# A change to a kernel

A Trainium2 kernel in Tile. Each change is traced through the code before it is run; then its result is given, and at the end why.

## The inputs

From the reference program:

~~~python
kernel_name = 'mk_gnn_ffn_d4_gnn_r16_d9afd5'
~~~

The reference program's inputs, by name, type and shape:

~~~text
x: float32 [625, 512]
src: int32 [20000]
dst: int32 [20000]
edge_type_32: int32 [20000]
edge_weight: float32 [20000]
edge_weight1: float32 [20000, 1]
L0_gnn_weight: float32 [8, 512, 512]
L0_gnn_bias: float32 [512]
L0_ffn_Wg: float32 [512, 16]
L0_ffn_bg: float32 [16]
L0_ffn_We: float32 [16, 512, 512]
L0_ffn_be: float32 [16, 512]
L1_gnn_W_conv: float32 [512, 128]
L1_gnn_b_conv: float32 [128]
L1_gnn_W_lin: float32 [128, 512]
L1_gnn_b_lin: float32 [512]
L1_ffn_gate_weight: float32 [1, 512, 8]
L1_ffn_experts: float32 [8, 512, 512]
L2_gnn_bases: float32 [8, 512, 512]
L2_gnn_w_comp: float32 [32, 8]
L2_gnn_h_bias: float32 [512]
L2_ffn_W_ih: float32 [4, 2048, 512]
L2_ffn_W_hh: float32 [4, 2048, 512]
L2_ffn_b_ih: float32 [4, 2048]
L2_ffn_b_hh: float32 [4, 2048]
L2_ffn_W_sel: float32 [4, 1536]
L2_ffn_b_sel: float32 [4]
L3_gnn_W1: float32 [512, 1024]
L3_gnn_att_src1: float32 [4, 256]
L3_gnn_att_dst1: float32 [4, 256]
L3_gnn_b1: float32 [1024]
L3_gnn_W2: float32 [1024, 1024]
L3_gnn_att_src2: float32 [4, 256]
L3_gnn_att_dst2: float32 [4, 256]
L3_gnn_b2: float32 [1024]
L3_gnn_fcW: float32 [1024, 512]
L3_gnn_fcb: float32 [512]
L3_ffn_r_w1: float32 [512, 128]
L3_ffn_r_b1: float32 [128]
L3_ffn_r_w2: float32 [128, 3]
L3_ffn_r_b2: float32 [3]
L3_ffn_wq0: float32 [512, 512]
L3_ffn_wk0: float32 [512, 512]
L3_ffn_wv0: float32 [512, 512]
L3_ffn_wo0: float32 [512, 512]
L3_ffn_wq1: float32 [512, 512]
L3_ffn_wk1: float32 [512, 256]
L3_ffn_wv1: float32 [512, 256]
L3_ffn_wo1: float32 [512, 512]
L3_ffn_wq2: float32 [512, 512]
L3_ffn_wk2: float32 [512, 64]
L3_ffn_wv2: float32 [512, 64]
L3_ffn_wo2: float32 [512, 512]
~~~

## The kernel

This version passes the check below. Parts that the changes do not touch are left out, as marked.

~~~python
from contextlib import ExitStack
import concourse.bass as bass
import concourse.tile as tile
from concourse import mybir
from concourse._compat import with_exitstack
from concourse.masks import make_identity
F32 = mybir.dt.float32
F16 = mybir.dt.float16
BF16 = mybir.dt.bfloat16
I32 = mybir.dt.int32
U32 = mybir.dt.uint32
AF = mybir.ActivationFunctionType
ALU = mybir.AluOpType
AX = mybir.AxisListType
PSUM = bass.MemoryType.PSUM
DRAM = bass.MemoryType.DRAM
N = 625
D = 512
E = 20000
P = 125
NT = N // P
DC = D // 128
EC = E // P
SPLIT = ((0, 512), (512, N))
class _Kernel:
    def __init__(self, tc, a, out):
        self.tc, self.nc, self.a, self.out = tc, tc.nc, a, out
    def row_bcast(self, ap, n, parts=P):
        return bass.AP(tensor=ap.tensor, offset=ap.offset, ap=[[0, parts], [1, n]])
    def layer_norm(self, pool):
        nc, x = self.nc, self.x
        st = pool.tile([P, NT, 6], F32, name="ln_st")
        mv = pool.tile([P, NT, 2], F32, name="ln_mv")
        rs = pool.tile([P, NT], F32, name="ln_rs")
        xn = pool.tile([P, NT, D], F32, name="ln_x")
# ... lines 36 to 46 left out
    def transpose_nodes(self, src, dst, psum):
        nc = self.nc
        for t in range(NT):
            ps = psum.tile([128, DC, P], F32, name="tr_ps")
            for c in range(DC):
                nc.tensor.transpose(ps[:, c, :], src[:, t, c * 128 : (c + 1) * 128], self.ident[:P, :P])
            nc.vector.tensor_copy(dst[:, :, t * P : (t + 1) * P], ps)
    def setup(self, ctx):
        tc, nc, a = self.tc, self.nc, self.a
        const = self.const = ctx.enter_context(tc.tile_pool(name="const", bufs=1))
        self.dram = ctx.enter_context(tc.tile_pool(name="dram", bufs=1, space=DRAM))
        self.x = const.tile([P, NT, D], F32, name="x")
        nc.sync.dma_start(self.x, a["x"].rearrange("(t p) c -> p t c", p=P))
        self.ident = const.tile([128, 128], F32, name="ident")
        make_identity(nc, self.ident)
        self.eps = const.tile([P, 1], F32, name="eps")
        nc.vector.memset(self.eps, 1e-5)
        self.ones = const.tile([128, 128], F32, name="ones")
        nc.vector.memset(self.ones, 1.0)
        self.iota = const.tile([P, N], F16, name="iota")
        nc.gpsimd.iota(self.iota, pattern=[[1, N]], base=0, channel_multiplier=0,
                       allow_small_or_imprecise_dtypes=True)
        self.node = const.tile([P, NT], F32, name="node")
# ... lines 70 to 72 left out
    def graph(self):
        tc, nc, a, const = self.tc, self.nc, self.a, self.const
        def edges(name, key, dtype):
            e = const.tile([P, EC], dtype, name=name)
            nc.sync.dma_start(e, a[key].rearrange("(p c) -> p c", p=P))
            return e
# ... lines 79 to 83 left out
        self.src = const.tile([P, EC], F32, name="src_f")
        self.dst = const.tile([P, EC], F32, name="dst_f")
        nc.vector.tensor_copy(self.src, self.src_i)
        nc.vector.tensor_copy(self.dst, dst_i)
        self.count = const.tile([P, NT, N], F32, name="count")
        self.deg_w = const.tile([P, NT], F32, name="deg_w")
        with tc.tile_pool(name="graph", bufs=1) as pool, tc.tile_pool(
            name="onehot", bufs=4
        ) as oh, tc.tile_pool(name="graph_ps", bufs=1, space=PSUM) as psum:
            w3 = pool.tile([P, EC, 3], BF16, name="w3")
            rest = pool.tile([P, EC], F32, name="w_rest")
# ... lines 95 to 99 left out
            R = N - 512
            main = [psum.tile([P, 512], F32, name=f"cnt{t}") for t in range(NT)]
            side = [psum.tile([P, 512], F32, name=f"cnt_side{i}") for i in range(2)]
# ... lines 103 to 106 left out
            for c in range(EC):
                s1 = oh.tile([P, N], BF16, name="src_1h")
                d1 = oh.tile([P, N], BF16, name="dst_1h")
# ... lines 110 to 123 left out
    def gather_sum(self, table, width, index, weight, finish):
        tc, nc = self.tc, self.nc
        with tc.tile_pool(name="gather", bufs=6) as gp, tc.tile_pool(
            name="wonehot", bufs=4
        ) as oh, tc.tile_pool(name="gather_ps", bufs=1, space=PSUM) as psum:
            acc = [psum.tile([P, 512], F32, name=f"acc{t}") for t in range(NT)]
            for c in range(EC):
                m = gp.tile([P, width], F32, name="msg")
                nc.gpsimd.indirect_dma_start(
                    out=m, out_offset=None, in_=table,
                    in_offset=bass.IndirectOffsetOnAxis(ap=index[:, c : c + 1], axis=0),
                )
                w1 = oh.tile([P, N], F32, name="dst_w")
                nc.vector.tensor_scalar(w1, self.iota, self.dst[:, c : c + 1], weight[:, c : c + 1],
                                        op0=ALU.is_equal, op1=ALU.mult)
                for t in range(NT):
                    nc.tensor.matmul(acc[t][:, :width], w1[:, t * P : (t + 1) * P], m,
                                     start=c == 0, stop=c == EC - 1)
            for t in range(NT):
                finish(t, acc[t][:, :width])
    def bias_row(self, pool, key, name="bias"):
        b = pool.tile([P, D], F32, name=name)
        self.nc.sync.dma_start(b, self.row_bcast(self.a[key], D))
        return b
    def inv_sqrt(self, pool, deg, name):
        nc = self.nc
        shape = list(deg.shape)
        r = pool.tile(shape, F32, name=name)
        pos = pool.tile(shape, F32, name=name + "_pos")
        nc.vector.tensor_scalar(r, deg, 1e-30, None, op0=ALU.max)
        nc.scalar.activation(r, r, AF.Sqrt)
        nc.vector.reciprocal(r, r)
        nc.vector.tensor_scalar(pos, deg, 0.0, None, op0=ALU.is_gt)
        nc.vector.tensor_mul(r, r, pos)
        return r
    def store(self):
        self.nc.sync.dma_start(self.out.rearrange("(t p) c -> p t c", p=P), self.x)
    def l0_gnn(self):
        tc, nc, a, x = self.tc, self.nc, self.a, self.x
        K = 8
        with ExitStack() as ctx:
            pool = ctx.enter_context(tc.tile_pool(name="ch", bufs=1))
            wp = ctx.enter_context(tc.tile_pool(name="ch_w", bufs=2))
            tp = ctx.enter_context(tc.tile_pool(name="ch_t", bufs=3))
            xn = self.layer_norm(pool)
            bias = self.bias_row(pool, "L0_gnn_bias")
            lap = pool.tile([P, NT, N], F32, name="lap")
            with tc.tile_pool(name="ch_deg", bufs=1) as dp, tc.tile_pool(
                name="ch_deg_ps", bufs=1, space=PSUM
            ) as psum:
                col = psum.tile([P, NT], F32, name="deg_col")
                row = psum.tile([P, 1024], F32, name="deg_row")
# ... lines 176 to 191 left out
            psum = ctx.enter_context(tc.tile_pool(name="ch_ps", bufs=1, space=PSUM))
            acc = [psum.tile([P, D], F32, name=f"ch_acc{t}") for t in range(NT)]
            prev, cur = None, xn
            for k in range(K):
                w = wp.tile([128, DC, D], F32, name="ch_wk")
                nc.sync.dma_start(w, a["L0_gnn_weight"][k].rearrange("(c p) o -> p c o", p=128))
                if k:
                    nxt = tp.tile([P, NT, D], F32, name="ch_x")
                    for t in range(NT):
                        ps = psum.tile([P, D], F32, name="ch_l", bufs=2)
# ... lines 202 to 211 left out
                xT = wp.tile([128, DC, N], F32, name="ch_xT")
                for t in range(NT):
                    ps = psum.tile([128, DC, P], F32, name="ch_tr")
# ... lines 215 to 225 left out
    def l0_ffn(self):
        tc, nc, a, x = self.tc, self.nc, self.a, self.x
        NE = 16
        with tc.tile_pool(name="sw", bufs=1) as pool, tc.tile_pool(
            name="sw_ps", bufs=2, space=PSUM
        ) as psum, tc.tile_pool(name="sw_ps1", bufs=1, space=PSUM) as ps1:
            wg = pool.tile([128, DC, NE], F32, name="wg")
            nc.sync.dma_start(wg, a["L0_ffn_Wg"].rearrange("(c p) e -> p c e", p=128))
            bg = pool.tile([1, NE], F32, name="bg")
            nc.sync.dma_start(bg, a["L0_ffn_bg"].rearrange("(o e) -> o e", o=1))
            xn = self.layer_norm(pool)
            mean = pool.tile([128, DC], F32, name="mean")
            pm = ps1.tile([128, DC], F32, name="mean_ps")
# ... lines 239 to 243 left out
            pl = ps1.tile([1, NE], F32, name="gate_ps")
            for c in range(DC):
                nc.tensor.matmul(pl, mean[:, c : c + 1], wg[:, c, :], start=c == 0, stop=c == DC - 1)
            sc = pool.tile([1, NE], F32, name="scores")
            st = pool.tile([1, 4], F32, name="sm")
# ... lines 249 to 253 left out
            mx = pool.tile([1, 8], F32, name="mx")
            ix = pool.tile([1, 8], U32, name="ix")
            nc.vector.max_with_indices(mx, ix, sc)
            e = nc.sync.value_load(ix[0:1, 0:1], min_val=0, max_val=NE - 1)
            w = pool.tile([128, DC, D], F32, name="we")
# ... lines 259 to 261 left out
            b = pool.tile([1, D], F32, name="be")
            nc.sync.dma_start(b, a["L0_ffn_be"][bass.ds(e, 1), :])
            pg = ps1.tile([P, 1], F32, name="gate_col")
            nc.tensor.matmul(pg, self.ones[:1, :P], mx[:, 0:1], start=True, stop=True)
            gate = pool.tile([P, 1], F32, name="gate")
            nc.vector.tensor_copy(gate, pg)
            xT = pool.tile([128, DC, N], F32, name="xT")
            self.transpose_nodes(xn, xT, psum)
            for t in range(NT):
                ps = psum.tile([P, D], F32, name="y_ps")
# ... lines 272 to 277 left out
    def l1_gnn(self):
        tc, nc, a, x = self.tc, self.nc, self.a, self.x
        H = 128
        with tc.tile_pool(name="gc", bufs=1) as pool:
            wc = pool.tile([128, DC, H], F32, name="wc")
            nc.sync.dma_start(wc, a["L1_gnn_W_conv"].rearrange("(c p) h -> p c h", p=128))
            wl = pool.tile([H, D], F32, name="wl")
            nc.sync.dma_start(wl, a["L1_gnn_W_lin"])
            bc = pool.tile([P, H], F32, name="bc")
            nc.sync.dma_start(bc, self.row_bcast(a["L1_gnn_b_conv"], H))
            bias = self.bias_row(pool, "L1_gnn_b_lin")
            table = self.dram.tile([N, H], F32, name="conv_table")
            xn = self.layer_norm(pool)
            deg = pool.tile([P, NT], F32, name="deg")
            nc.vector.tensor_scalar_add(deg, self.deg_w, 1.0)
            dinv = self.inv_sqrt(pool, deg, "dinv")
            h = pool.tile([P, NT, H], F32, name="h")
            agg = pool.tile([P, NT, H], F32, name="agg")
            with tc.tile_pool(name="gc_ps", bufs=2, space=PSUM) as psum:
                xT = pool.tile([128, DC, N], F32, name="xT")
                self.transpose_nodes(xn, xT, psum)
                for t in range(NT):
                    ps = psum.tile([P, H], F32, name="h_ps")
# ... lines 301 to 304 left out
            nc.sync.dma_start(table.rearrange("(t p) h -> p t h", p=P), h)
            def finish(t, ps):
                nc.vector.tensor_add(agg[:, t, :], ps, h[:, t, :])
                nc.vector.scalar_tensor_tensor(agg[:, t, :], agg[:, t, :], dinv[:, t : t + 1], bc,
                                               op0=ALU.mult, op1=ALU.add)
            self.gather_sum(table, H, self.src_i, self.ew, finish)
            with tc.tile_pool(name="gc_ps2", bufs=2, space=PSUM) as psum, tc.tile_pool(
                name="gc2", bufs=2
            ) as p2:
                for t in range(NT):
                    pt = psum.tile([H, P], F32, name="aggT_ps")
                    nc.tensor.transpose(pt, agg[:, t, :], self.ident[:P, :P])
                    aT = p2.tile([H, P], F32, name="aggT")
                    nc.scalar.copy(aT, pt)
                    ps = psum.tile([P, D], F32, name="lin_ps")
# ... lines 320 to 322 left out
    def l1_ffn(self):
        tc, nc, a, x = self.tc, self.nc, self.a, self.x
        NE, ITERS = 8, 8
        M = N // NE
        with ExitStack() as ctx:
            pool = ctx.enter_context(tc.tile_pool(name="ec", bufs=1))
            p2 = ctx.enter_context(tc.tile_pool(name="ec2", bufs=2))
            psum = ctx.enter_context(tc.tile_pool(name="ec_ps", bufs=2, space=PSUM))
            gw = pool.tile([128, DC, NE], F32, name="gw")
            nc.sync.dma_start(gw, a["L1_ffn_gate_weight"].rearrange("h (c p) e -> p (h c) e", p=128))
            xn = self.layer_norm(pool)
            xT = pool.tile([128, DC, N], F32, name="xT")
            self.transpose_nodes(xn, xT, psum)
            g = pool.tile([P, NT, NE], F32, name="gates")
            for t in range(NT):
                ps = psum.tile([P, NE], F32, name="small_ps")
# ... lines 339 to 342 left out
            for _ in range(ITERS):
                ps = psum.tile([P, NE], F32, name="small_ps")
                for t in range(NT):
                    nc.tensor.matmul(ps, self.ones[:P, :P], g[:, t, :], start=t == 0, stop=t == NT - 1)
                rc = p2.tile([P, NE], F32, name="rc")
                nc.vector.reciprocal(rc, ps)
                nc.vector.tensor_mul(g, g, rc[:, None, :].to_broadcast([P, NT, NE]))
                rr = p2.tile([P, NT], F32, name="rr")
# ... lines 351 to 353 left out
            before = pool.tile([P, NT, N], BF16, name="before")
# ... lines 355 to 357 left out
            gt = pool.tile([P, NT, NE], F32, name="greater")
            eq = pool.tile([P, NT, NE], F32, name="equal")
            scratch = pool.tile([P, N], BF16, name="scratch")
            for e in range(NE):
                pr = psum.tile([P, 1024], F32, name="row_ps", bufs=1)
# ... lines 363 to 366 left out
                row = p2.tile([P, N], F32, name="row")
# ... lines 368 to 376 left out
            sel = pool.tile([P, NT, NE], F32, name="sel")
            nc.vector.tensor_scalar(sel, gt, float(M), None, op0=ALU.is_lt)
            free = pool.tile([P, NT, NE], F32, name="free")
# ... lines 380 to 384 left out
            for e in range(NE):
                w = p2.tile([128, DC, D], F32, name="expert")
                nc.sync.dma_start(w, a["L1_ffn_experts"][e].rearrange("(c p) o -> p c o", p=128))
                for t in range(NT):
                    ps = psum.tile([P, D], F32, name="y_ps")
# ... lines 390 to 392 left out
                    nc.vector.scalar_tensor_tensor(x[:, t, :], ps, sel[:, t, e : e + 1], x[:, t, :],
                                                   op0=ALU.mult, op1=ALU.add)
    def l2_gnn(self):
        tc, nc, a, x = self.tc, self.nc, self.a, self.x
        R, NB = 32, 8
        table = self.dram.tile([R * N, D], F32, name="rel_table")
        with tc.tile_pool(name="rg", bufs=1) as pool, tc.tile_pool(name="rg2", bufs=2) as p2:
            bases = pool.tile([128, NB, DC, D], F32, name="bases")
            for b in range(NB):
                nc.sync.dma_start(bases[:, b], a["L2_gnn_bases"][b].rearrange("(c p) o -> p c o", p=128))
            wc = pool.tile([128, R, NB], F32, name="w_comp")
# ... lines 404 to 407 left out
            with tc.tile_pool(name="rg_ps", bufs=2, space=PSUM) as psum:
                xn = self.layer_norm(pool)
                xT = pool.tile([128, DC, N], F32, name="xT")
                self.transpose_nodes(xn, xT, psum)
                for r in range(R):
                    w = p2.tile([128, DC, D], F32, name="w_rel")
                    nc.scalar.activation(w, bases[:, 0], AF.Copy, scale=wc[:, r, 0:1])
                    wf = w.rearrange("p c o -> p (c o)")
                    for b in range(1, NB):
                        nc.vector.scalar_tensor_tensor(
                            wf, bases[:, b].rearrange("p c o -> p (c o)"), wc[:, r, b : b + 1], wf,
                            op0=ALU.mult, op1=ALU.add,
                        )
                    h = p2.tile([P, NT, D], F32, name="h_rel")
                    for t in range(NT):
                        ps = psum.tile([P, D], F32, name="h_ps")
                        for c in range(DC):
                            nc.tensor.matmul(ps, xT[:, c, t * P : (t + 1) * P], w[:, c, :],
                                             start=c == 0, stop=c == DC - 1)
                        nc.scalar.copy(h[:, t, :], ps)
                    nc.sync.dma_start(
                        table[r * N : (r + 1) * N, :].rearrange("(t p) o -> p t o", p=P), h
                    )
        with tc.tile_pool(name="rs", bufs=1) as pool:
            bias = self.bias_row(pool, "L2_gnn_h_bias")
            row = pool.tile([P, EC], F32, name="row_f")
            idx = pool.tile([P, EC], I32, name="row_i")
            nc.vector.tensor_copy(row, self.type_i)
            nc.vector.scalar_tensor_tensor(row, row, float(N), self.src, op0=ALU.mult, op1=ALU.add)
            nc.vector.tensor_copy(idx, row)
            def finish(t, ps):
                nc.vector.tensor_add(x[:, t, :], x[:, t, :], bias)
                nc.vector.tensor_add(x[:, t, :], ps, x[:, t, :])
            self.gather_sum(table, D, idx, self.ew1, finish)
    def l2_ffn(self):
        tc, nc, a, x = self.tc, self.nc, self.a, self.x
        S, G, B = 4, 8192, 16
        with ExitStack() as ctx:
            wpool = ctx.enter_context(tc.tile_pool(name="whh", bufs=1))
            whh = wpool.tile([128, S, DC, DC, D], F32, name="whh")
            for s in range(S):
                nc.sync.dma_start(
                    whh[:, s].rearrange("p k j n -> p k (j n)"),
                    a["L2_ffn_W_hh"][s].rearrange("k p n -> p k n"),
                )
            wsel = wpool.tile([128, 3 * DC, S], F32, name="wsel")
            nc.sync.dma_start(wsel, a["L2_ffn_W_sel"].rearrange("(k p) s -> p k s", p=128))
            gx = self.dram.tile([N, G], F32, name="gx")
            hs = self.dram.tile([N, D], F32, name="hs")
            xl = self.dram.tile([N, S], F32, name="xl")
            with ExitStack() as gin:
                pool = gin.enter_context(tc.tile_pool(name="gin", bufs=1))
                psum = gin.enter_context(tc.tile_pool(name="gin_ps", bufs=2, space=PSUM))
                xT = pool.tile([128, DC, N], F32, name="xT")
                with tc.tile_pool(name="gin_ln", bufs=1) as lp:
                    self.transpose_nodes(self.layer_norm(lp), xT, psum)
                p2 = gin.enter_context(tc.tile_pool(name="gin2", bufs=2))
                bsel = pool.tile([P, S], F32, name="bsel")
                nc.sync.dma_start(bsel, self.row_bcast(a["L2_ffn_b_sel"], S))
                xls = pool.tile([P, NT, S], F32, name="xls")
                for t in range(NT):
                    ps = psum.tile([P, S], F32, name="xl_ps")
                    for k in range(DC):
                        nc.tensor.matmul(ps, xT[:, k, t * P : (t + 1) * P], wsel[:, 2 * DC + k, :],
                                         start=k == 0, stop=k == DC - 1)
                    nc.vector.tensor_add(xls[:, t, :], ps, bsel)
                nc.sync.dma_start(xl.rearrange("(t p) s -> p t s", p=P), xls)
                wih = a["L2_ffn_W_ih"].rearrange("(k p) g -> p k g", p=128)
                for c in range(G // D):
                    cs = slice(c * D, (c + 1) * D)
                    w = p2.tile([128, DC, D], F32, name="wih")
                    nc.sync.dma_start(w, wih[:, :, cs])
                    b1 = p2.tile([P, D], F32, name="bih")
                    b2 = p2.tile([P, D], F32, name="bhh")
                    nc.scalar.dma_start(b1, self.row_bcast(a["L2_ffn_b_ih"][cs], D))
                    nc.scalar.dma_start(b2, self.row_bcast(a["L2_ffn_b_hh"][cs], D))
                    nc.gpsimd.tensor_add(b1, b1, b2)
                    for t in range(NT):
                        ps = psum.tile([P, D], F32, name="gx_ps")
                        o = p2.tile([P, D], F32, name="gxo", bufs=4)
                        for k in range(DC):
                            nc.tensor.matmul(ps, xT[:, k, t * P : (t + 1) * P], w[:, k, :],
                                             start=k == 0, stop=k == DC - 1)
                        nc.vector.tensor_add(o, ps, b1)
                        nc.sync.dma_start(gx[t * P : (t + 1) * P, cs], o)
            st = ctx.enter_context(tc.tile_pool(name="cell", bufs=1))
            wk = ctx.enter_context(tc.tile_pool(name="cellw", bufs=2))
            psum = ctx.enter_context(tc.tile_pool(name="cell_ps", bufs=2, space=PSUM))
            cT = st.tile([DC, 128], F32, name="c_state")
            hcT = st.tile([128, 2 * DC], F32, name="hc_T")
            hz = st.tile([128, DC, DC * DC], F32, name="h_spread")
            lg = st.tile([1, 8], F32, name="logits")
            nc.vector.memset(hz, 0.0)
            nc.vector.memset(lg, -3.0e38)
            def cell(gates, h, first=False):
                sg = wk.tile([DC, 3, 128], F32, name="sg")
                tg = wk.tile([DC, 128], F32, name="tg")
                nc.scalar.activation(sg, gates[:, 0 : 3 * 128], AF.Sigmoid)
                nc.scalar.activation(tg, gates[:, 3 * 128 :], AF.Tanh)
                if first:
                    nc.vector.tensor_mul(cT, sg[:, 0, :], tg)
                else:
                    ig = wk.tile([DC, 128], F32, name="ig")
                    nc.vector.tensor_mul(cT, cT, sg[:, 1, :])
                    nc.vector.tensor_mul(ig, sg[:, 0, :], tg)
                    nc.vector.tensor_add(cT, cT, ig)
                tcn = wk.tile([DC, 128], F32, name="tcn")
                nc.scalar.activation(tcn, cT, AF.Tanh)
                nc.vector.tensor_mul(h, sg[:, 2, :], tcn)
                ps = psum.tile([128, 2 * DC], F32, name="hc_ps")
                nc.tensor.transpose(ps[:, DC:], cT, self.ident[:DC, :DC])
                nc.tensor.transpose(ps[:, :DC], h, self.ident[:DC, :DC])
                nc.vector.tensor_copy(hcT, ps)
                nc.vector.tensor_copy(
                    hz[:, :, 0 : DC * DC : DC + 1],
                    ps[:, :DC, None].to_broadcast([128, DC, DC]),
                )
            g0 = st.tile([DC, 2, 256], F32, name="g0")
            h0 = st.tile([DC, 128], F32, name="h0")
            nc.sync.dma_start(
                g0, gx[0, :].rearrange("(q j s n) -> s j q n", q=2, j=DC, s=S)[0]
            )
            cell(g0.rearrange("j q n -> j (q n)"), h0, first=True)
            nc.sync.dma_start(hs[0, :].rearrange("(j n) -> j n", j=DC), h0)
            gx_rows = gx.rearrange("t (r n) -> (t r) n", r=8)
            xl_flat = xl.rearrange("(o t) s -> o (t s)", o=1)
            with tc.For_i(0, (N - 1) // B) as i:
                gxb = wk.tile([128, S, 256], F32, name="gxb")
                nc.sync.dma_start(
                    gxb.rearrange("p s n -> p (s n)"), gx_rows[bass.ds(i * (8 * B) + 8, 8 * B), :]
                )
                xlb = wk.tile([1, B, S], F32, name="xlb")
                nc.sync.dma_start(
                    xlb.rearrange("o t s -> o (t s)"), xl_flat[:, bass.ds(i * (S * B) + S, S * B)]
                )
                hb = wk.tile([DC, B, 128], F32, name="hb")
                for t in range(B):
                    pl = psum.tile([1, S], F32, name="lg_ps")
                    for k in range(2 * DC):
                        nc.tensor.matmul(pl, hcT[:, k : k + 1], wsel[:, k, :],
                                         start=k == 0, stop=k == 2 * DC - 1)
                    nc.vector.tensor_add(lg[:, :S], pl, xlb[:, t, :])
                    mx = wk.tile([1, 8], F32, name="mx")
                    ix = wk.tile([1, 8], U32, name="ix")
                    nc.vector.max_with_indices(mx, ix, lg)
                    s = nc.tensor.value_load(ix[0:1, 0:1], min_val=0, max_val=S - 1)
                    pg = psum.tile([DC, D], F32, name="gate_ps")
                    for k in range(DC):
                        for j in range(DC):
                            nc.tensor.matmul(
                                pg, hz[:, k, j * DC : (j + 1) * DC],
                                whh[:, bass.ds(s, 1), k, j, :].rearrange("p o n -> p (o n)"),
                                start=k == 0 and j == 0, stop=False,
                            )
                    for q in range(2):
                        nc.tensor.matmul(
                            pg[:, q * 256 : (q + 1) * 256],
                            self.ident[:, t * 8 + q * DC : t * 8 + (q + 1) * DC],
                            gxb[:, bass.ds(s, 1), :].rearrange("p o n -> p (o n)"),
                            start=False, stop=q == 1,
                        )
                    cell(pg, hb[:, t, :])
                nc.sync.dma_start(
                    hs[bass.ds(i * B + 1, B), :].rearrange("t (j n) -> j t n", j=DC), hb
                )
            for t in range(NT):
                hsb = wk.tile([P, D], F32, name="hsb")
                nc.sync.dma_start(hsb, hs[t * P : (t + 1) * P, :])
                nc.vector.tensor_add(x[:, t, :], x[:, t, :], hsb)
    def l3_gnn(self):
        tc, nc, a, x = self.tc, self.nc, self.a, self.x
        HEADS, HID = 4, 256
        HC = HEADS * HID
        with ExitStack() as ctx:
            pool = ctx.enter_context(tc.tile_pool(name="ga", bufs=1))
            p2 = ctx.enter_context(tc.tile_pool(name="ga2", bufs=2))
            xn = self.layer_norm(pool)
            cnt = pool.tile([P, NT, N], F32, name="cnt_loops")
            neg = pool.tile([P, NT, N], F32, name="neg")
            for t in range(NT):
                nc.vector.scalar_tensor_tensor(cnt[:, t, :], self.iota, self.node[:, t : t + 1],
                                               self.count[:, t, :], op0=ALU.is_equal, op1=ALU.add)
                nc.vector.tensor_scalar(neg[:, t, :], cnt[:, t, :], 0.0, -1e30, op0=ALU.is_equal,
                                        op1=ALU.mult)
            fT = pool.tile([128, HC // 128, N], F32, name="fT")
            with tc.tile_pool(name="ga_tr", bufs=2, space=PSUM) as psum:
                self.transpose_nodes(xn, fT[:, :DC, :], psum)
            def layer(n, kc):
                h = pool.tile([P, NT, HC], F32, name="h")
                att = pool.tile([P, 2, HC], F32, name="att")
                nc.sync.dma_start(att[:, 0, :], self.row_bcast(a[f"L3_gnn_att_src{n}"], HC))
                nc.sync.dma_start(att[:, 1, :], self.row_bcast(a[f"L3_gnn_att_dst{n}"], HC))
                b = pool.tile([128, HC // 128], F32, name="b")
                nc.sync.dma_start(b, a[f"L3_gnn_b{n}"].rearrange("(c p) -> p c", p=128))
                al = pool.tile([P, 2, HEADS, NT], F32, name="al")
                scr = pool.tile([P, HID], F32, name="scr")
                wsrc = a[f"L3_gnn_W{n}"].rearrange("(c p) o -> p c o", p=128)
                with tc.tile_pool(name="ga_h", bufs=2, space=PSUM) as psum:
                    for lo in range(0, HC, 512):
                        w = p2.tile([128, 8, 512], F32, name="w")
                        nc.sync.dma_start(w[:, :kc], wsrc[:, :, lo : lo + 512])
                        for t in range(NT):
                            ps = psum.tile([P, 512], F32, name="h_ps")
                            for c in range(kc):
                                nc.tensor.matmul(ps, fT[:, c, t * P : (t + 1) * P], w[:, c, :],
                                                 start=c == 0, stop=c == kc - 1)
                            nc.scalar.copy(h[:, t, lo : lo + 512], ps)
                for t in range(NT):
                    for hd in range(HEADS):
                        for s in range(2):
                            cs = slice(hd * HID, (hd + 1) * HID)
                            nc.vector.scalar_tensor_tensor(
                                scr, h[:, t, cs], 1.0, att[:, s, cs], op0=ALU.mult, op1=ALU.mult,
                                accum_out=al[:, s, hd, t : t + 1],
                            )
                with tc.tile_pool(name="ga_ps", bufs=2, space=PSUM) as psum:
                    for hd in range(HEADS):
                        attention(h, al, b, hd, psum)
            def attention(h, al, b, hd, psum):
                pr = psum.tile([P, 1024], F32, name="blk_ps")
                for t in range(NT):
                    o = t * P if t < 4 else 512
                    nc.tensor.transpose(pr[:, o : o + P],
                                        al[:, 0, hd, t : t + 1].to_broadcast([P, P]),
                                        self.ident[:P, :P])
                row = p2.tile([P, N], F32, name="row")
                nc.scalar.copy(row[:, : 4 * P], pr[:, : 4 * P])
                nc.scalar.copy(row[:, 4 * P :], pr[:, 512 : 512 + P])
                m = p2.tile([P, NT], F32, name="m")
                sm = p2.tile([P, NT], F32, name="sm")
                ad = al[:, 1, hd, :]
                pT = p2.tile([P, NT, N], F32, name="pT", bufs=1)
                z = p2.tile([P, NT, N], F32, name="z", bufs=1)
# ... lines 641 to 657 left out
                for c in range(HID // 128):
                    cc = hd * (HID // 128) + c
                    ps = psum.tile([128, 1024], F32, name="o_ps")
# ... lines 661 to 668 left out
            with tc.tile_pool(name="ga_fc", bufs=2, space=PSUM) as psum:
                w = p2.tile([128, 8, 512], F32, name="w")
                nc.sync.dma_start(w, a["L3_gnn_fcW"].rearrange("(c p) o -> p c o", p=128))
                for t in range(NT):
                    ps = psum.tile([P, D], F32, name="fc_ps")
# ... lines 674 to 678 left out
    def transpose_square(self, src, dst, t, psum):
        nc = self.nc
        ps = psum.tile([P, 1024], F32, name="blk_ps")
        for k in range(NT):
            o = k * P if k < 4 else 512
            nc.tensor.transpose(ps[:, o : o + P], src[:, k * P : (k + 1) * P], self.ident[:P, :P])
        ts = slice(t * P, (t + 1) * P)
        nc.scalar.copy(dst[:, :4, ts], ps[:, : 4 * P].rearrange("p (k q) -> p k q", q=P))
        nc.vector.tensor_copy(dst[:, 4, ts], ps[:, 512 : 512 + P])
    def l3_ffn(self):
        tc, nc, a, x = self.tc, self.nc, self.a, self.x
        HEADS, DK, NO, RH = 8, 64, 3, 128
        with ExitStack() as ctx:
            pool = ctx.enter_context(tc.tile_pool(name="at", bufs=1))
            p2 = ctx.enter_context(tc.tile_pool(name="at2", bufs=2))
            r1 = pool.tile([128, DC, RH], F32, name="r1")
            nc.sync.dma_start(r1, a["L3_ffn_r_w1"].rearrange("(c p) h -> p c h", p=128))
            rb1 = pool.tile([RH, 1], F32, name="rb1")
            nc.sync.dma_start(rb1, a["L3_ffn_r_b1"].rearrange("(p o) -> p o", o=1))
            r2 = pool.tile([RH, NO], F32, name="r2")
            nc.sync.dma_start(r2, a["L3_ffn_r_w2"])
            rb2 = pool.tile([1, NO], F32, name="rb2")
            nc.sync.dma_start(rb2, a["L3_ffn_r_b2"].rearrange("(o e) -> o e", o=1))
            xn = self.layer_norm(pool)
            xT = pool.tile([128, DC, N], F32, name="xT")
            mean = pool.tile([128, DC], F32, name="mean")
            hid = pool.tile([RH, 1], F32, name="hid")
            sc = pool.tile([1, 8], F32, name="scores")
            st = pool.tile([1, 4], F32, name="sm")
            mx = pool.tile([1, 8], F32, name="mx")
            ix = pool.tile([1, 8], U32, name="ix")
            with tc.tile_pool(name="at_ps0", bufs=1, space=PSUM) as ps1:
                self.transpose_nodes(xn, xT, ps1)
                pm = ps1.tile([128, DC], F32, name="mean_ps")
# ... lines 713 to 717 left out
                ph = ps1.tile([RH, 1], F32, name="hid_ps")
# ... lines 719 to 721 left out
                pl = ps1.tile([1, NO], F32, name="lg_ps")
# ... lines 723 to 733 left out
            for name in ("wq", "wk", "wv", "wo"):
                w = pool.tile([128, DC, D], F32, name=name)
# ... lines 736 to 740 left out
            qT = pool.tile([128, DC, N], F32, name="qT")
            kT = pool.tile([128, DC, N], F32, name="kT")
            v = pool.tile([P, NT, D], F32, name="v")
            oT = pool.tile([128, DC, N], F32, name="oT")
            psum = ctx.enter_context(tc.tile_pool(name="at_ps", bufs=2, space=PSUM))
            for dst, w in ((qT, wq), (kT, wk)):
                for m in range(DC):
                    ps = psum.tile([128, 1024], F32, name="big_ps")
# ... lines 749 to 753 left out
            for t in range(NT):
                ps = psum.tile([P, 1024], F32, name="big_ps")
# ... lines 756 to 760 left out
            for hd in range(HEADS):
                rows, m = slice((hd % 2) * DK, (hd % 2 + 1) * DK), hd // 2
                pT = p2.tile([P, NT, N], F32, name="pT")
                for t in range(NT):
                    ps = psum.tile([P, 1024], F32, name="big_ps")
# ... lines 766 to 768 left out
                    sm = p2.tile([P, 4], F32, name="smx")
                    nc.vector.tensor_reduce(sm[:, 0:1], ps[:, :N], axis=AX.X, op=ALU.max)
                    nc.vector.tensor_scalar_mul(sm[:, 1:2], sm[:, 0:1], -scale)
                    p = p2.tile([P, N], F32, name="p")
# ... lines 773 to 777 left out
                ps = psum.tile([128, 1024], F32, name="big_ps")
# ... lines 779 to 783 left out
            for t in range(NT):
                ps = psum.tile([P, 1024], F32, name="big_ps")
# ... lines 786 to 789 left out
_STAGES = ("l0_gnn", "l0_ffn", "l1_gnn", "l1_ffn", "l2_gnn", "l2_ffn", "l3_gnn", "l3_ffn")
@with_exitstack
def kernel_body(ctx: ExitStack, tc, a, out):
    k = _Kernel(tc, a, out)
    k.setup(ctx)
    for stage in _STAGES:
        getattr(k, stage)()
    k.store()
def _layouts(a):
    import numpy as np
    a = {k: np.asarray(v) for k, v in a.items()}
# ... lines 801 to 810 left out
        sets = []
# ... lines 812 to 820 left out
def kernel(**inputs):
# ... lines 822 to 825 left out
    for name, v in _layouts(inputs).items():
        arrays[f"in_{name}"] = v
        aps[name] = nc.dram_tensor(
            f"in_{name}", v.shape, mybir.dt.from_np(v.dtype), kind="ExternalInput"
        ).ap()
    out = nc.dram_tensor("out", (N, D), F32, kind="ExternalOutput").ap()
# ... lines 832 to 836 left out
~~~

## The check

Each version is built for the chip and then run in the instruction-level simulator with its race detector on. The run must end, and the outputs must be finite and agree with the reference within bounds. A version can fail by a data race, a semaphore race, a deadlock, NaN or inf, wrong values, a read of memory that it has not written, or a refusal by the build. The simulator fills memory that was never written with NaN and refuses most reads of bytes that still belong to an earlier tile. Tile gives a tile its slot at its first write; tiles of one tag take their slots in the order in which the code first writes them, while other ready work may be reordered; a deadlock over slots is found when the kernel is built.

## Change 1, to the kernel above

~~~diff
--- before.py
+++ after.py
@@ -441,20 +441,32 @@
             self.gather_sum(table, D, idx, self.ew1, finish)
     def l2_ffn(self):
         tc, nc, a, x = self.tc, self.nc, self.a, self.x
-        S, G, B = 4, 8192, 16
+        S, G, ROW = 4, 8192, 2052
         with ExitStack() as ctx:
             wpool = ctx.enter_context(tc.tile_pool(name="whh", bufs=1))
             whh = wpool.tile([128, S, DC, DC, D], F32, name="whh")
             for s in range(S):
-                nc.sync.dma_start(
-                    whh[:, s].rearrange("p k j n -> p k (j n)"),
-                    a["L2_ffn_W_hh"][s].rearrange("k p n -> p k n"),
-                )
-            wsel = wpool.tile([128, 3 * DC, S], F32, name="wsel")
-            nc.sync.dma_start(wsel, a["L2_ffn_W_sel"].rearrange("(k p) s -> p k s", p=128))
-            gx = self.dram.tile([N, G], F32, name="gx")
+                for j in range(DC):
+                    rows = a["L2_ffn_W_hh"][s, j].rearrange("(b n) (j g) -> n b j g", n=32, g=D)
+                    for b in range(DC):
+                        nc.sync.dma_start(whh[32 * j : 32 * j + 32, s, b, :, 0:256], rows[:, b, :, 256:512])
+                        nc.sync.dma_start(whh[32 * j : 32 * j + 32, s, b, :, 256:512], rows[:, b, :, 0:256])
+            wsel = wpool.tile([128, DC, S], F32, name="wsel")
+            nc.sync.dma_start(
+                wsel, a["L2_ffn_W_sel"][2 * D : 3 * D, :].rearrange("(k p) s -> p k s", p=128)
+            )
+            wrep = wpool.tile([128, 2, 128], F32, name="wrep")
+            nc.vector.memset(wrep, 0.0)
+            wt = a["L2_ffn_W_sel"].tensor
+            for j in range(DC):
+                for v in range(2):
+                    nc.scalar.dma_start(
+                        wrep[32 * j : 32 * j + S, v, :],
+                        bass.AP(tensor=wt, offset=a["L2_ffn_W_sel"].offset + (v * D + j * 128) * S,
+                                ap=[[1, S], [S, 128]]),
+                    )
+            gxp = self.dram.tile([N, DC, 3, ROW], BF16, name="gxp")
             hs = self.dram.tile([N, D], F32, name="hs")
-            xl = self.dram.tile([N, S], F32, name="xl")
             with ExitStack() as gin:
                 pool = gin.enter_context(tc.tile_pool(name="gin", bufs=1))
                 psum = gin.enter_context(tc.tile_pool(name="gin_ps", bufs=2, space=PSUM))
@@ -464,17 +476,28 @@
                 p2 = gin.enter_context(tc.tile_pool(name="gin2", bufs=2))
                 bsel = pool.tile([P, S], F32, name="bsel")
                 nc.sync.dma_start(bsel, self.row_bcast(a["L2_ffn_b_sel"], S))
+                def summands(out, value, shape):
+                    rest = p2.tile([P] + shape, F32, name="rest_%d" % len(shape))
+                    nc.scalar.copy(out[:, 0], value)
+                    nc.gpsimd.tensor_sub(rest, value, out[:, 0])
+                    nc.scalar.copy(out[:, 1], rest)
+                    nc.vector.tensor_sub(out[:, 2], rest, out[:, 1])
                 xls = pool.tile([P, NT, S], F32, name="xls")
+                xl3 = pool.tile([P, 3, NT, S], BF16, name="xl3")
                 for t in range(NT):
                     ps = psum.tile([P, S], F32, name="xl_ps")
                     for k in range(DC):
-                        nc.tensor.matmul(ps, xT[:, k, t * P : (t + 1) * P], wsel[:, 2 * DC + k, :],
+                        nc.tensor.matmul(ps, xT[:, k, t * P : (t + 1) * P], wsel[:, k, :],
                                          start=k == 0, stop=k == DC - 1)
                     nc.vector.tensor_add(xls[:, t, :], ps, bsel)
-                nc.sync.dma_start(xl.rearrange("(t p) s -> p t s", p=P), xls)
+                summands(xl3, xls, [NT, S])
+                for t in range(NT):
+                    for j in range(DC):
+                        nc.scalar.dma_start(gxp[t * P : (t + 1) * P, j, :, 4 * D :], xl3[:, :, t, :])
                 wih = a["L2_ffn_W_ih"].rearrange("(k p) g -> p k g", p=128)
                 for c in range(G // D):
                     cs = slice(c * D, (c + 1) * D)
+                    off, j, s0 = (256, 0)[c // 8], c // 2 % 4, c % 2 * 2
                     w = p2.tile([128, DC, D], F32, name="wih")
                     nc.sync.dma_start(w, wih[:, :, cs])
                     b1 = p2.tile([P, D], F32, name="bih")
@@ -484,96 +507,145 @@
                     nc.gpsimd.tensor_add(b1, b1, b2)
                     for t in range(NT):
                         ps = psum.tile([P, D], F32, name="gx_ps")
-                        o = p2.tile([P, D], F32, name="gxo", bufs=4)
+                        o = p2.tile([P, D], F32, name="gxo")
+                        o3 = p2.tile([P, 3, D], BF16, name="gxo3")
                         for k in range(DC):
                             nc.tensor.matmul(ps, xT[:, k, t * P : (t + 1) * P], w[:, k, :],
                                              start=k == 0, stop=k == DC - 1)
                         nc.vector.tensor_add(o, ps, b1)
-                        nc.sync.dma_start(gx[t * P : (t + 1) * P, cs], o)
-            st = ctx.enter_context(tc.tile_pool(name="cell", bufs=1))
-            wk = ctx.enter_context(tc.tile_pool(name="cellw", bufs=2))
-            psum = ctx.enter_context(tc.tile_pool(name="cell_ps", bufs=2, space=PSUM))
-            cT = st.tile([DC, 128], F32, name="c_state")
-            hcT = st.tile([128, 2 * DC], F32, name="hc_T")
-            hz = st.tile([128, DC, DC * DC], F32, name="h_spread")
-            lg = st.tile([1, 8], F32, name="logits")
-            nc.vector.memset(hz, 0.0)
-            nc.vector.memset(lg, -3.0e38)
-            def cell(gates, h, first=False):
-                sg = wk.tile([DC, 3, 128], F32, name="sg")
-                tg = wk.tile([DC, 128], F32, name="tg")
-                nc.scalar.activation(sg, gates[:, 0 : 3 * 128], AF.Sigmoid)
-                nc.scalar.activation(tg, gates[:, 3 * 128 :], AF.Tanh)
-                if first:
-                    nc.vector.tensor_mul(cT, sg[:, 0, :], tg)
-                else:
-                    ig = wk.tile([DC, 128], F32, name="ig")
-                    nc.vector.tensor_mul(cT, cT, sg[:, 1, :])
-                    nc.vector.tensor_mul(ig, sg[:, 0, :], tg)
-                    nc.vector.tensor_add(cT, cT, ig)
-                tcn = wk.tile([DC, 128], F32, name="tcn")
-                nc.scalar.activation(tcn, cT, AF.Tanh)
-                nc.vector.tensor_mul(h, sg[:, 2, :], tcn)
-                ps = psum.tile([128, 2 * DC], F32, name="hc_ps")
-                nc.tensor.transpose(ps[:, DC:], cT, self.ident[:DC, :DC])
-                nc.tensor.transpose(ps[:, :DC], h, self.ident[:DC, :DC])
-                nc.vector.tensor_copy(hcT, ps)
-                nc.vector.tensor_copy(
-                    hz[:, :, 0 : DC * DC : DC + 1],
-                    ps[:, :DC, None].to_broadcast([128, DC, DC]),
-                )
-            g0 = st.tile([DC, 2, 256], F32, name="g0")
-            h0 = st.tile([DC, 128], F32, name="h0")
-            nc.sync.dma_start(
-                g0, gx[0, :].rearrange("(q j s n) -> s j q n", q=2, j=DC, s=S)[0]
-            )
-            cell(g0.rearrange("j q n -> j (q n)"), h0, first=True)
-            nc.sync.dma_start(hs[0, :].rearrange("(j n) -> j n", j=DC), h0)
-            gx_rows = gx.rearrange("t (r n) -> (t r) n", r=8)
-            xl_flat = xl.rearrange("(o t) s -> o (t s)", o=1)
-            with tc.For_i(0, (N - 1) // B) as i:
-                gxb = wk.tile([128, S, 256], F32, name="gxb")
-                nc.sync.dma_start(
-                    gxb.rearrange("p s n -> p (s n)"), gx_rows[bass.ds(i * (8 * B) + 8, 8 * B), :]
-                )
-                xlb = wk.tile([1, B, S], F32, name="xlb")
-                nc.sync.dma_start(
-                    xlb.rearrange("o t s -> o (t s)"), xl_flat[:, bass.ds(i * (S * B) + S, S * B)]
-                )
-                hb = wk.tile([DC, B, 128], F32, name="hb")
-                for t in range(B):
-                    pl = psum.tile([1, S], F32, name="lg_ps")
-                    for k in range(2 * DC):
-                        nc.tensor.matmul(pl, hcT[:, k : k + 1], wsel[:, k, :],
-                                         start=k == 0, stop=k == 2 * DC - 1)
-                    nc.vector.tensor_add(lg[:, :S], pl, xlb[:, t, :])
-                    mx = wk.tile([1, 8], F32, name="mx")
-                    ix = wk.tile([1, 8], U32, name="ix")
-                    nc.vector.max_with_indices(mx, ix, lg)
-                    s = nc.tensor.value_load(ix[0:1, 0:1], min_val=0, max_val=S - 1)
-                    pg = psum.tile([DC, D], F32, name="gate_ps")
-                    for k in range(DC):
-                        for j in range(DC):
-                            nc.tensor.matmul(
-                                pg, hz[:, k, j * DC : (j + 1) * DC],
-                                whh[:, bass.ds(s, 1), k, j, :].rearrange("p o n -> p (o n)"),
-                                start=k == 0 and j == 0, stop=False,
-                            )
-                    for q in range(2):
-                        nc.tensor.matmul(
-                            pg[:, q * 256 : (q + 1) * 256],
-                            self.ident[:, t * 8 + q * DC : t * 8 + (q + 1) * DC],
-                            gxb[:, bass.ds(s, 1), :].rearrange("p o n -> p (o n)"),
-                            start=False, stop=q == 1,
-                        )
-                    cell(pg, hb[:, t, :])
-                nc.sync.dma_start(
-                    hs[bass.ds(i * B + 1, B), :].rearrange("t (j n) -> j t n", j=DC), hb
-                )
+                        summands(o3, o, [D])
+                        for s in range(2):
+                            at = (s0 + s) * D + off
+                            nc.sync.dma_start(gxp[t * P : (t + 1) * P, j, :, at : at + 256],
+                                              o3[:, :, s * 256 : (s + 1) * 256])
+            self.recurrence(ctx, whh, wrep, gxp, hs)
+            pool = ctx.enter_context(tc.tile_pool(name="hsb", bufs=2))
             for t in range(NT):
-                hsb = wk.tile([P, D], F32, name="hsb")
+                hsb = pool.tile([P, D], F32, name="hsb")
                 nc.sync.dma_start(hsb, hs[t * P : (t + 1) * P, :])
                 nc.vector.tensor_add(x[:, t, :], x[:, t, :], hsb)
+    def recurrence(self, ctx, whh, wrep, gxp, hs):
+        tc, nc = self.tc, self.nc
+        S, ROW, HB = 4, 2052, 5
+        PE, DVE, ACT, SP = nc.tensor, nc.vector, nc.scalar, nc.sync
+        st = ctx.enter_context(tc.tile_pool(name="cell", bufs=1))
+        psum = ctx.enter_context(tc.tile_pool(name="cell_ps", bufs=1, space=PSUM))
+        f = lambda name, *shape: st.tile([128, *shape], F32, name=name)
+        c, cf, ig, so, tg, tcn, ow, hT = (f(n, 128) for n in ("c", "cf", "ig", "so", "tg", "tcn", "ow", "hT"))
+        sif, scr, pa, hb = f("sif", 256), f("scr", 2, 128), f("pa", 2), f("hb", 2 * HB, 128)
+        mx = st.tile([1, 8], F32, name="mx")
+        ix = st.tile([1, 8], U32, name="ix")
+        gs = st.tile([128, ROW], BF16, name="gs")
+        pick = st.tile([128, 128], BF16, name="pick")
+        quarter = f("quarter", DC)
+        three = st.tile([128, 1], BF16, name="three")
+        sets = f("sets", S)
+        A = psum.tile([128, D], F32, name="gate_a")
+        B = psum.tile([128, D], F32, name="gate_b")
+        lg = psum.tile([1, D], F32, name="logits")
+        nc.vector.tensor_reduce(
+            quarter, self.ident[:, : 3 * DC].rearrange("p (j q) -> p j q", q=3), axis=AX.X, op=ALU.add
+        )
+        nc.vector.tensor_copy(
+            pick.rearrange("p (j r) -> p j r", r=32), quarter[:, :, None].to_broadcast([128, DC, 32])
+        )
+        nc.vector.tensor_copy(three, quarter[:, 0:1])
+        nc.vector.tensor_reduce(
+            sets, self.ident.rearrange("p (j r) -> p r j", r=32)[:, :S, :], axis=AX.X, op=ALU.add
+        )
+        nc.vector.memset(gs, 0.0)
+        nc.vector.memset(c, 0.0)
+        nc.vector.memset(lg[:, :8], -3.0e38)
+        sem = lambda n: tc.alloc_semaphore("cell_" + n)
+        s_gx, s_free, s_a, s_b, s_lg, s_act, s_c, s_v, s_pc, s_ph, s_h, s_ix, s_t, s_out = (
+            sem(n) for n in "gx free a b lg act c v pc ph h ix t out".split()
+        )
+        def after(ins, s, value):
+            return ins.wait_op(s, value, "sem-ge")
+        def gates(s, wait=None):
+            for j in range(DC):
+                q = slice(32 * j, 32 * j + 32)
+                PE.matmul(A[q, :384], pick[:, q], gs[:, s * D + 128 : (s + 1) * D],
+                          start=True, stop=wait is None)
+            for j in range(DC):
+                q = slice(32 * j, 32 * j + 32)
+                m = PE.matmul(B[q, :128], pick[:, q], gs[:, s * D : s * D + 128],
+                              start=True, stop=wait is None)
+            m.then_inc(s_free)
+            if wait is None:
+                return
+            for out, lo, hi, done in ((A[:, :384], 128, D, s_a), (B[:, :128], 0, 128, s_b)):
+                for b in range(DC):
+                    for j in range(DC):
+                        m = PE.matmul(out[32 * j : 32 * j + 32], hT[:, 32 * b : 32 * b + 32],
+                                      whh[:, s, b, j, lo:hi], start=False, stop=b == DC - 1)
+                        if wait:
+                            wait(m)
+                            wait = None
+                m.then_inc(done)
+        with tc.tile_critical():
+            after(PE.nop(), s_gx, 16)
+            gates(0)
+            PE.nop().then_inc(s_a)
+            PE.nop().then_inc(s_b)
+            step, rows, picks = (PE.alloc_register("cell_" + n) for n in ("step", "rows", "picks"))
+            PE.reg_mov(step, 1)
+            PE.reg_mov(rows, 32)
+            PE.reg_mov(picks, 2)
+            with PE.Fori(0, N - 1):
+                after(PE.matmul(lg[:, :S], three, gs[:, S * D :], start=True, stop=False), s_gx, rows)
+                after(PE.matmul(lg[:, :S], pa[:, 0:1], sets, start=False, stop=False), s_pc, step)
+                after(PE.matmul(lg[:, :S], pa[:, 1:2], sets, start=False, stop=True), s_ph, step).then_inc(s_lg)
+                PE.wait_ge(s_ix, picks)
+                s = PE.value_load(ix[0:1, 0:1], min_val=0, max_val=S - 1)
+                for arm in PE.Switch(s, S):
+                    gates(arm, lambda m: after(m, s_t, step))
+                PE.reg_add(step, step, 1)
+                PE.reg_add(rows, rows, 16)
+                PE.reg_add(picks, picks, 2)
+            for t in range(N):
+                after(ACT.activation(sif, A[:, 128:384], AF.Sigmoid), s_a, t + 1).then_inc(s_act)
+                ACT.activation(tg, A[:, 0:128], AF.Tanh).then_inc(s_act)
+                after(ACT.activation(so, B[:, 0:128], AF.Sigmoid), s_b, t + 1).then_inc(s_act)
+                after(ACT.activation(tcn, c, AF.Tanh), s_c, t + 1).then_inc(s_act)
+            for t in range(N):
+                h = hb[:, t % (2 * HB), :]
+                after(DVE.tensor_mul(cf, sif[:, 128:256], c), s_act, 4 * t + 1).then_inc(s_v)
+                after(DVE.tensor_mul(ig, sif[:, 0:128], tg), s_act, 4 * t + 2).then_inc(s_v)
+                after(DVE.tensor_add(c, cf, ig), s_v, 3 * t + 2).then_inc(s_c)
+                if t < N - 1:
+                    after(
+                        DVE.scalar_tensor_tensor(scr[:, 0], c, 1.0, wrep[:, 1], op0=ALU.mult,
+                                                 op1=ALU.mult, accum_out=pa[:, 0:1]), s_c, t + 1,
+                    ).then_inc(s_pc)
+                after(DVE.tensor_mul(ow, so, wrep[:, 0]), s_act, 4 * t + 3).then_inc(s_v)
+                if t < N - 1:
+                    DVE.wait_ge(s_v, 3 * t + 3)
+                    after(
+                        DVE.scalar_tensor_tensor(scr[:, 1], ow, 1.0, tcn, op0=ALU.mult,
+                                                 op1=ALU.mult, accum_out=pa[:, 1:2]), s_act, 4 * t + 4,
+                    ).then_inc(s_ph)
+                if t >= 2 * HB:
+                    DVE.wait_ge(s_out, 16 * (t // HB - 1))
+                after(DVE.tensor_mul(h, so, tcn), s_act, 4 * t + 4).then_inc(s_h)
+                if t < N - 1:
+                    after(DVE.max(mx, lg[:, :8]), s_lg, t + 1).then_inc(s_ix)
+                    after(DVE.max_index(ix, mx, lg[:, :8]), s_ix, 2 * t + 1).then_inc(s_ix)
+                    after(DVE.transpose(hT, h), s_h, t + 1).then_inc(s_t)
+            for t in range(N):
+                d = SP.dma_start(gs[: 3 * DC, :], gxp[t].rearrange("j q g -> (j q) g"))
+                if t:
+                    after(d, s_free, t)
+                d.then_inc(s_gx, 16)
+                if t % HB == HB - 1:
+                    g = t // HB
+                    after(
+                        SP.dma_start(
+                            hs[g * HB : (g + 1) * HB, :].rearrange("t (j n) -> j t n", j=DC),
+                            hb.rearrange("(j r) t n -> j r t n", r=32)[:, 0, g % 2 * HB : (g % 2 + 1) * HB, :],
+                        ), s_h, t + 1,
+                    ).then_inc(s_out, 16)
+            SP.wait_ge(s_out, 16 * (N // HB))
     def l3_gnn(self):
         tc, nc, a, x = self.tc, self.nc, self.a, self.x
         HEADS, HID = 4, 256
~~~

### Trace

1. Hunks in order.
- Hunk 1: `B` becomes `ROW = 2052`; `whh` is loaded in 32-partition blocks with swapped 256-column halves; `wsel` shrinks to rows `2*D:3*D`; new `wrep` [128,2,128] is memset, then gets 8 strided DMAs; DRAM `gx` and `xl` are replaced by bf16 `gxp` [625,4,3,2052].
- Hunk 2: new `summands` (three bf16 parts, tags `rest_1`, `rest_2`); `xl3` goes to `gxp[..., 2048:]`; `off, j, s0` are computed.
- Hunk 3: `o` drops to 2 bufs, new `o3`, stores into `gxp`; the Tile-scheduled cell and `For_i` go, and Tile's waits with them; `recurrence` adds PSUM `A`, `B`, `lg`, 14 semaphores and one `tile_critical` with PE, ACT, DVE and SP streams; new pool `hsb`.

2. Is `gxp` fully written? For c=0: off 256, j 0, s0 0, `at` = 256 and 768. For c=1: 1280, 1792. For c=8: off 0, `at` = 0, 512; c=15: j 3, `at` = 1024, 1536. With `4 * D :` covering 2048..2051 for each j, all 2052 columns are written. The old order i,f,o,g becomes o,g,i,f. `A` takes columns 128:512 (g,i,f), `B` takes o; `sif = A[:,128:384]`, `tg = A[:,0:128]` agree. `whh` has the same swap.

3. `whh` contraction. `DVE.transpose(hT, h)` works in 32×32 blocks, so `hT[32j+n, 32b+r] = h[32j+r, 32b+n]`, hidden index j*128+32b+n. `rows[:, b]` puts row 32b+n of chunk j on partition 32j+n. These agree, given the old use of `W_hh[s, k]` as 128 rows; `_layouts` is partly left out.

4. Operands in `summands`: GpSimd `tensor_sub` reads `o` or `xls`, both SBUF, so the PSUM ban is not touched. `out[:, 0]` is written by `nc.scalar.copy` before it is read; the stage is under Tile. `gs` rows 12..127 are memset to 0, `c` to 0, `wrep` rows other than 32j..32j+3 to 0.

5. PSUM flags. `A`, `B`, `lg` take one bank each. Each `start=True` matmul writes its own quadrant q, and the Trainium skill, "PSUM — Partial Sum Buffer", says the clear covers bank × written quadrant, so the four groups are independent. `lg[:, 4:8]` keeps −3e38, since only bits are cleared.

6. Counts. `s_gx`: DMA t waits `s_free >= t`, so only one `gs` load is in flight; PE waits 16, then `rows` = 32 for step 1, up to 16·625 = 10000 for step 624. `s_free` gets 625 increments and the largest wait is 624. `s_act` gets 4 per step, `s_v` 3 per step (cf 3t+1, ig 3t+2, ow 3t+3), `s_ix` 2 per step for t ≤ 623; PE waits `picks` = 2 at step 1, 1248 at step 624. No wait exceeds its total.

7. Deadlock? Step 1 on PE needs `s_pc`, `s_ph` ≥ 1 from DVE t=0, which need only ACT t=0. DVE t=0 then waits `s_lg >= 1`, which follows; `s_t` comes after `max_index`, and PE waits on it after the switch. SP store g waits `s_h >= 5g+5` and precedes load 5g+5; h(5g+4) needs no load later than 5g+4, already issued. The chain has no cycle.

8. First step: is `s_a` a completion signal? `gates(0)` returns at `if wait is None`, and then come `PE.nop().then_inc(s_a)` and `PE.nop().then_inc(s_b)`. ACT t=0 runs `after(ACT.activation(sif, A[:, 128:384], ...), s_a, 1)`. The same skill page warns that a nop is a sequencer instruction that waits only for earlier instructions to be dispatched, so an increment on a trailing nop can fire while the matmul is in flight; it calls the pattern matmul, nop increment, PSUM read unsafe. The only engine-attached increment in `gates(0)` is `m.then_inc(s_free)`, and only SP waits on `s_free`. ACT has no other wait before reading `A`, and `so` reads `B` on `s_b >= 1`, also from a nop. So the eight matmul writes into `A` and `B` and ACT's reads of the same banks and quadrants are unordered at t=0. This is a data race, present on every schedule.

9. The opening `after(PE.nop(), s_gx, 16)` is a wait on the sequencer ahead of the matmuls' dispatch; load 0 is the only incrementer until `s_free >= 1`, so the read of `gs` follows the load.

10. Later steps on `A`, `B`. From step 1, `m.then_inc(done)` sits on the last matmul, and the Trainium skill, "TensorE: Matmul & The Clock Gate", states matmuls complete in program order. Overwrite of `A` at step t+1 follows `s_ix >= 2t+2`, and the `s_ph` op of step t waited `s_act >= 4t+4`, which covers all four ACT ops. Ordered.

11. `lg`: PE's `start=True` write at step k+1 follows its own wait `s_ix >= 2k`, the completion of `max_index` of DVE step k−1, the last reader. `gs` reload t waits `s_free >= t`, on a matmul later than the `lg` matmul reading `gs`. Both close.

12. `ix` and `hT`: the next `max_index` needs `s_lg` of the next PE trip, issued after `value_load`. The next `transpose` follows `max` waiting on that `s_lg`, whose matmul completes after the `hT` readers. `pa` is rewritten after ACT of the next step, itself after `s_a`.

13. `s_out`: at t=10 DVE waits 16 before reusing slot 0; store 1 needs `s_h >= 10` (h(9)), already done, so store 1 could be in flight with store 0 unless store 0 has ended. Store 0 was issued at t=4, and nothing waits on it before store 1 is issued at t=9. The Trainium skill, "DMA: Bandwidth & Descriptors", warns that two DMAs on one semaphore can fill the count together. This is a possible semaphore race, met at t=10. The final wait is 16·125 = 2000, matching 125 stores.

14. DVE neighbours: `cf` at step t+1 reads `c`, written at step t, ordered through `s_c` → ACT → `s_act`; `c = cf + ig` waits `s_v >= 3t+2`; ACT `tcn` of step t finishes before `c` is rewritten, via `s_ph` → PE → `s_a`. `max_index` waits on `max` at 2t+1.

15. Space: `whh` is 128 KiB as before, and `wrep` in the same pool adds 1; in `gin`, `o` gives up 4 KiB, `o3` adds 6, `rest` about 4. With `x`, `count` and constants near 30 KiB, `xT` 10, `wih` 16 and biases 8, the sum is near 207 KiB. In bytes: whh 131072, wsel 64, wrep 1024, xT 10000, xls/xl3/bsel about 256, wih 16384, b1/b2 8192, o 4096, o3 6144, rest 4256, giving 181488; printed `const` tiles x 10240, count 12500, ident and ones 1024, iota 1250, about eight edge tiles 5120, giving about 30200. The total, about 211700, lies just under the usable space of about 212,800; parts of `graph` and `setup` are left out, so the margin is not firm.

16. Weighing. A refusal for space, or over the unusual register waits, `Switch` or large semaphore values, is possible but not shown by printed lines. The nop-signalled `s_a`/`s_b` race of step 8 is certain and comes at t=0, ahead of the possible `s_out` race at t=10. The forecast is a data race on PSUM `A` between `gates(0)` and ACT's first activation.

Verdict before the run: it fails with a data race (chance of passing: 10 in 100).

### Result

The version read memory that it had not written, or went out of bounds.

~~~text
RuntimeError: Attempt to read data for psum tensor gate_a_11509 (id: 454) accessed memory that's potentially conflicting with
  - tr_ps_10100 (line 50, id: 368)
~~~

## Trying a fix

Step 8: ACT's read of `gate_a` (454) outran the `gates(0)` matmuls, so it met bytes of `tr_ps` (368, line 50). The nops must follow the matmul-attached `s_free`. Step 13's `s_out` is likewise reached without store 0's completion; each store must await its predecessor.

~~~diff
--- before.py
+++ after.py
@@ -587,4 +587,5 @@
             after(PE.nop(), s_gx, 16)
             gates(0)
+            PE.wait_ge(s_free, 1)
             PE.nop().then_inc(s_a)
             PE.nop().then_inc(s_b)
@@ -640,4 +641,6 @@
                 if t % HB == HB - 1:
                     g = t // HB
+                    if g:
+                        SP.wait_ge(s_out, 16 * g)
                     after(
                         SP.dma_start(
~~~

The last `B` matmul of `gates(0)` increments `s_free`, and matmuls complete in order, so both nops now follow all eight writes. The count stays at one until the loop. Store g now waits for 16·g, which the g earlier stores supply, so no cycle arises. No space is added. A later fault hidden by the stop at t=0, in the register waits or the switch, remains the main risk. Chance of passing: 77 in 100.

The patched version passed the check.

The pass bears out the nop fault; the patched version was not run on a chip. It cures the fault. `s_a` now also awaits the `B` matmuls, giving up that overlap at t=0. "must follow" is too strong: increments on the last `A` and `B` matmuls would also serve. "each store must await its predecessor" is too strong as well: one semaphore for each half of `hb` would also serve, and without the hunk the count can be, not always is, reached before store 0 completes. The `s_out` hazard was possible, not shown, and its hunk, untested alone, holds SP's next `gs` load behind the previous store.

## Why change 1 failed

The rule that decides the case is from the Trainium skill, "PSUM — Partial Sum Buffer": a nop waits only for earlier instructions to be dispatched, so its increment is no completion signal. A wait on a count attached to the last matmul supplies the completion. `after(PE.nop(), s_gx, 16)` waits and increments nothing, so it may stay. Before the change Tile ordered the reads of `pg`.

A chip would be exposed too (not run): that page calls the pattern unsafe and says overlapping accesses to one bank and quadrant raise `PSUM_COLLISION` and mostly return wrong data.

The trace in hindsight. Step 8 found the cause. Its last sentence, "This is a data race, present on every schedule.", led step 16 to forecast "a data race on PSUM `A`" as the report. The hazard is real, but an unordered write and read need not be reported as a race.

No step asked what `A` holds before `gates(0)`. Step 4 listed the memsets of `gs`, `c` and `wrep`, and step 5 covered `lg`, but neither noted that `A` and `B` have none. The printed code shows `A = psum.tile([128, D], F32, name="gate_a")` with no write ahead of the critical section, and earlier PSUM pools, `gin_ps` among them, already closed. A read released early therefore meets an earlier tile's bytes, which the check refuses.

Step 13's hazard rests on sound counting, but the failing run stopped before t=10 could show it, and the patched version closes it.

To carry over. In a hand-synchronised section, check that every step, a peeled first one included, signals completion from the producing engine instruction or a later one of that engine that completes after it, after a wait on one of these, or from a drain, and not from a bare trailing nop. Where the write that a read can overtake is the tile's first write, the report may be a refused read of an earlier tile's bytes, and not a race.
